# Reordering the start-up of the two-layer graph kernel: setup work is interleaved differently and the first group's second-pair attention moves into the main loop's slot plan

A Trainium2 kernel in Tile, reviewed for correctness before it was run.

## The reference

~~~python
import numpy as np
import jax
import jax.numpy as jnp
def _softmax(x, axis=-1):
    return jax.nn.softmax(x, axis=axis)
def _gelu(x):
    return jax.nn.gelu(x, approximate=True)
def _silu(x):
    return jax.nn.silu(x)
def _sigmoid(x):
    return jax.nn.sigmoid(x)
def _layernorm(x, axis=-1, eps=1e-5):
    m = jnp.mean(x, axis=axis, keepdims=True)
    v = jnp.var(x, axis=axis, keepdims=True)
    return (x - m) / jnp.sqrt(v + eps)
def _scatter_add(tgt, idx, src, axis=0):
    return tgt.at[idx].add(src)
def _segment_sum(src, seg, n):
    return jax.ops.segment_sum(src, seg, n)
kernel_name = 'mk_adj_preln_d2_adj_256_6af9d3'
def setup_inputs(seed: int = 0):
    np.random.seed(seed)
    _w = jnp.asarray
    def _rec_inputs():
        import jax
        import jax.numpy as jnp
        _gk = jax.random.key(seed)
        x = -0.0002928 + 1 * jax.random.normal(jax.random.fold_in(_gk, 1), (128, 128, 256), jnp.float32)
        _a = jax.random.bernoulli(jax.random.fold_in(_gk, 2), 0.03125, (128, 128, 128))
        _a = jnp.logical_or(_a, jnp.swapaxes(_a, -1, -2))
        _a = jnp.logical_or(_a, jnp.eye(128, dtype=bool))
        _af = _a.astype(jnp.float32)
        _af = _af * jax.random.uniform(jax.random.fold_in(_gk, 3), (128, 128, 128), jnp.float32, 0.05, 1)
        adj = _af
        return x, adj
    x, adj = _rec_inputs()
    def _L0_gnn_setup():
        import jax, jax.numpy as jnp
        import numpy as np
        key = jax.random.key(seed)
        k1, k2, k3, k4 = jax.random.split(key, 4)
        B, N, F_in, F_out = (8, 2048, 256, 256)
        x = jax.random.normal(k1, (B, N, F_in), dtype=jnp.float32)
        adj = jax.random.uniform(k2, (B, N, N), dtype=jnp.float32)
        stdv = 1.0 / np.sqrt(F_out)
        weight = jax.random.uniform(k3, (F_in, F_out), dtype=jnp.float32, minval=-stdv, maxval=stdv)
        bias = jax.random.uniform(k4, (F_out,), dtype=jnp.float32, minval=-stdv, maxval=stdv)
        return {'x': x, 'adj': adj, 'weight': weight, 'bias': bias}
    _L0_gnn_all = _L0_gnn_setup()
    _L0_gnn_in = {k: v for k, v in _L0_gnn_all.items() if k in ('weight', 'bias', )}
    del _L0_gnn_all
    def _L1_gnn_setup():
        import jax, jax.numpy as jnp
        import numpy as np
        DIM = 256
        HEADS = 8
        BS = 8
        N = 1024
        NEG = -1000000000.0
        key = jax.random.key(seed)
        ks = jax.random.split(key, 8)
        feats = jax.random.normal(ks[0], (BS, N, DIM), dtype=jnp.float32)
        adj_mat = (jax.random.uniform(ks[1], (BS, N, N)) < 0.1).astype(jnp.float32)
        s = 1.0 / np.sqrt(DIM)
        fc_w = jax.random.normal(ks[2], (DIM, DIM * HEADS), dtype=jnp.float32) * s
        fc_b = jnp.zeros((DIM * HEADS,), dtype=jnp.float32)
        q_w = jax.random.normal(ks[3], (DIM, 1), dtype=jnp.float32) * s
        q_b = jnp.zeros((1,), dtype=jnp.float32)
        k_w = jax.random.normal(ks[4], (DIM, 1), dtype=jnp.float32) * s
        k_b = jnp.zeros((1,), dtype=jnp.float32)
        fp_w = jax.random.normal(ks[5], (DIM * HEADS, DIM), dtype=jnp.float32) * (1.0 / np.sqrt(DIM * HEADS))
        fp_b = jnp.zeros((DIM,), dtype=jnp.float32)
        return {'feats': feats, 'adj_mat': adj_mat, 'fc_w': fc_w, 'fc_b': fc_b, 'q_w': q_w, 'q_b': q_b, 'k_w': k_w, 'k_b': k_b, 'fp_w': fp_w, 'fp_b': fp_b}
    _L1_gnn_all = _L1_gnn_setup()
    _L1_gnn_in = {k: v for k, v in _L1_gnn_all.items() if k in ('fc_w', 'fc_b', 'q_w', 'q_b', 'k_w', 'k_b', 'fp_w', 'fp_b', )}
    del _L1_gnn_all
    return {
        "x": x,
        "adj": adj,
        "L0_gnn_weight": _L0_gnn_in["weight"],
        "L0_gnn_bias": _L0_gnn_in["bias"],
        "L1_gnn_fc_w": _L1_gnn_in["fc_w"],
        "L1_gnn_fc_b": _L1_gnn_in["fc_b"],
        "L1_gnn_q_w": _L1_gnn_in["q_w"],
        "L1_gnn_q_b": _L1_gnn_in["q_b"],
        "L1_gnn_k_w": _L1_gnn_in["k_w"],
        "L1_gnn_k_b": _L1_gnn_in["k_b"],
        "L1_gnn_fp_w": _L1_gnn_in["fp_w"],
        "L1_gnn_fp_b": _L1_gnn_in["fp_b"],
    }
def reference(x, adj, L0_gnn_weight, L0_gnn_bias, L1_gnn_fc_w, L1_gnn_fc_b, L1_gnn_q_w, L1_gnn_q_b, L1_gnn_k_w, L1_gnn_k_b, L1_gnn_fp_w, L1_gnn_fp_b):
    import jax
    import jax.numpy as jnp
    def _L0_gnn_ref(x, adj, weight, bias):
        import jax, jax.numpy as jnp
        import numpy as np
        support = jnp.einsum('bni,io->bno', x, weight)
        out = jnp.einsum('bnm,bmo->bno', adj, support)
        return out + bias
    def _L1_gnn_ref(feats, adj_mat, fc_w, fc_b, q_w, q_b, k_w, k_b, fp_w, fp_b):
        import jax, jax.numpy as jnp
        import numpy as np
        DIM = 256
        HEADS = 8
        BS = 8
        N = 1024
        NEG = -1000000000.0
        bs, n, dim = feats.shape
        feat_proj = (feats @ fc_w + fc_b).reshape(bs, n, HEADS, dim).transpose(0, 2, 1, 3)
        q = feat_proj @ q_w + q_b
        k = feat_proj @ k_w + k_b
        logits = q + jnp.swapaxes(k, -1, -2)
        masked = logits + (1.0 - adj_mat[:, None]) * NEG
        masked = jax.nn.leaky_relu(masked, negative_slope=0.01)
        attn = jax.nn.softmax(masked, axis=-1)
        out = attn @ feat_proj
        out = out.transpose(0, 2, 1, 3).reshape(bs, n, HEADS * dim)
        out = out @ fp_w + fp_b + feats
        return jax.nn.sigmoid(out)
    h = jnp.maximum(_layernorm(x, axis=-1), 0.0)
    x = x + _L0_gnn_ref(h, adj, L0_gnn_weight, L0_gnn_bias)
    h = jnp.maximum(_layernorm(x, axis=-1), 0.0)
    x = x + _L1_gnn_ref(h, adj, L1_gnn_fc_w, L1_gnn_fc_b, L1_gnn_q_w, L1_gnn_q_b, L1_gnn_k_w, L1_gnn_k_b, L1_gnn_fp_w, L1_gnn_fp_b)
    return x
_drawn_inputs = setup_inputs
def setup_inputs(seed=0):
    import zlib
    import numpy as np
    out = dict(_drawn_inputs(seed))
    spreads = {'L1_gnn_fc_b': (0.0, 0.661), 'L1_gnn_fp_b': (0.0, 0.646)}
    factors = {'L0_gnn_bias': 2.747}
    for name, (base, spread) in spreads.items():
        noise = np.random.default_rng([zlib.crc32(name.encode()), seed]).standard_normal(out[name].shape)
        drawn = base * np.exp(spread * noise) if base else spread * noise
        out[name] = jnp.asarray(drawn.astype(out[name].dtype))
    for name, factor in factors.items():
        out[name] = (out[name] * factor).astype(out[name].dtype)
    return out
~~~

## The kernel before

This version passed the check below.

~~~python
from contextlib import ExitStack
import concourse.bass as bass
import concourse.tile as tile
from concourse import mybir
from concourse.bass import ts
from concourse.masks import make_identity
from concourse._compat import with_exitstack
FP = mybir.dt.float32
AF = mybir.ActivationFunctionType
ALU = mybir.AluOpType
AX = mybir.AxisListType
PSUM = bass.MemoryType.PSUM
P = 128
D = 256
NC = D // P
H = 8
HD = H * D
GB = 4
Q = 32
NB = P // Q
NEG = -1000000000.0
EPS = 1e-5
@with_exitstack
def gnn_then_gat_kernel(
    ctx: ExitStack,
    tc: tile.TileContext,
    x: bass.AP,
    adj: bass.AP,
    w0: bass.AP,
    b0: bass.AP,
    fc_w: bass.AP,
    fc_b: bass.AP,
    q_w: bass.AP,
    q_b: bass.AP,
    k_w: bass.AP,
    k_b: bass.AP,
    fp_w: bass.AP,
    fp_b: bass.AP,
    out: bass.AP,
):
    nc = tc.nc
    NG = x.shape[0] // GB
    const = ctx.enter_context(tc.tile_pool(name="const", bufs=1))
    io = ctx.enter_context(tc.tile_pool(name="io", bufs=2))
    ident = const.tile([P, P], FP, name="ident")
    make_identity(nc, ident)
    eps = const.tile([P, 1], FP, name="eps")
    nc.vector.memset(eps, EPS)
    gp = ctx.enter_context(tc.tile_pool(name="group", bufs=2))
    at = ctx.enter_context(tc.tile_pool(name="attention", bufs=2))
    small = ctx.enter_context(tc.tile_pool(name="small", bufs=3))
    ps_m = ctx.enter_context(tc.tile_pool(name="ps_m", bufs=6, space=PSUM))
    ps_o = ctx.enter_context(tc.tile_pool(name="ps_o", bufs=1, space=PSUM))
    def load(g):
        xg = io.tile([P, GB, D], FP, name="xg", tag="xg")
        nc.sync.dma_start(xg, x[ts(g, GB)].rearrange("b n d -> n b d"))
        ag = io.tile([P, GB, P], FP, name="ag", tag="ag")
        nc.sync.dma_start(ag, adj[ts(g, GB)].rearrange("b n m -> n b m"))
        return xg, ag
    first = load(0)
    w0_sb = const.tile([P, NC, D], FP, name="w0_sb")
    nc.sync.dma_start(w0_sb, w0.rearrange("(c p) o -> p c o", p=P))
    b0_bc = const.tile([P, D], FP, name="b0_bc")
    nc.sync.dma_start(b0_bc, b0.partition_broadcast(P))
    fpb_bc = const.tile([P, D], FP, name="fpb_bc")
    wts = const.tile([P, 7, H, P], FP, name="wts")
    wt = [wts[:, m] for m in range(7)]
    wqk = const.tile([P, NC, Q], FP, name="wqk")
    nc.gpsimd.memset(wqk, 0.0)
    mq = const.tile([P, 1], FP, name="mq")
    mk = const.tile([P, 1], FP, name="mk")
    lb = const.tile([P, 1], FP, name="lb")
    rb = const.tile([P, 1], FP, name="rb")
    heads = const.tile([P, H], FP, name="heads")
    setup = ExitStack()
    sp = setup.enter_context(tc.tile_pool(name="setup", bufs=1))
    turning = ExitStack()
    tp_ = turning.enter_context(tc.tile_pool(name="turning", bufs=1, side="right"))
    NK = HD // P
    ROWS = NK + 2 * NC
    rows_in = sp.tile([ROWS, P], FP, name="rows_in")
    nc.sync.dma_start(rows_in[0:NK], fc_b.rearrange("(k p) -> k p", p=P))
    nc.sync.dma_start(rows_in[NK : NK + NC], q_w.rearrange("(c p) o -> c (p o)", p=P))
    nc.sync.dma_start(rows_in[NK + NC : ROWS], k_w.rearrange("(c p) o -> c (p o)", p=P))
    fcw = tp_.tile([P, NC, HD], FP, name="fcw")
    for c in range(NC):
        nc.sync.dma_start(fcw[:, c], fc_w[ts(c, P)])
    fpw = sp.tile([P, NK, D], FP, name="fpw")
    qkb = sp.tile([P, 2], FP, name="qkb")
    def more_loads():
        nc.sync.dma_start(fpw, fp_w.rearrange("(k p) o -> p k o", p=P))
        nc.sync.dma_start(qkb[:, 0:1], q_b.partition_broadcast(P))
        nc.sync.dma_start(qkb[:, 1:2], k_b.partition_broadcast(P))
        nc.sync.dma_start(fpb_bc, fp_b.partition_broadcast(P))
    fcwT = sp.tile([P, NK, D], FP, name="fcwT")
    cols = sp.tile([P, ROWS], FP, name="cols")
    ones = sp.tile([P, P], FP, name="ones")
    nc.gpsimd.memset(ones, 1.0)
    fcb_qk = sp.tile([P, NC, NB, Q], FP, name="fcb_qk")
    nc.gpsimd.memset(fcb_qk, 0.0)
    def setup_rows():
        cp = ps_m.tile([P, ROWS], FP, name="cp", tag="m")
        nc.tensor.transpose(cp, rows_in, ident[0:ROWS, 0:ROWS])
        nc.vector.tensor_copy(cols, cp)
        for two in range(2):
            for c in range(NC):
                nc.gpsimd.tensor_tensor(
                    fcb_qk[:, c, :, two * H : two * H + H],
                    cols[:, 0:NK].rearrange("p (h c) -> p c h", c=NC)[:, c]
                    .unsqueeze(1)
                    .to_broadcast([P, NB, H]),
                    cols[:, NK + two * NC + c : NK + two * NC + c + 1]
                    .unsqueeze(2)
                    .to_broadcast([P, NB, H]),
                    ALU.mult,
                )
        rows = sp.tile([P, Q], FP, name="rows")
        nc.vector.tensor_reduce(
            rows, ident.rearrange("p (g r) -> p r g", r=Q), AX.X, ALU.add
        )
        nc.vector.tensor_reduce(mq, rows[:, 0:H], AX.X, ALU.add)
        nc.vector.tensor_reduce(mk, rows[:, H : 2 * H], AX.X, ALU.add)
        nc.vector.tensor_tensor(heads, rows[:, 0:H], rows[:, H : 2 * H], ALU.add)
    def setup_turn(c):
        for k4 in range(NK // 4):
            tp = ps_m.tile([P, 4, P], FP, name="tp", tag="m")
            for kk in range(4):
                nc.tensor.transpose(tp[:, kk, :], fcw[:, c, ts(4 * k4 + kk, P)], ident)
            copy = nc.vector.tensor_copy if k4 % 2 else nc.scalar.copy
            copy(fcwT[:, ts(k4, 4), ts(c, P)], tp)
    def setup_wqk(c):
        qk_cols = cols[:, NK:ROWS].rearrange("p (two c) -> p c two", two=2)
        wp = ps_m.tile([P, H, 2], FP, name="wp", tag="m")
        for h in range(H):
            for kk in range(NC):
                nc.tensor.matmul(
                    wp[:, h, :],
                    lhsT=fcwT[:, NC * h + kk, ts(c, P)],
                    rhs=qk_cols[:, kk, :],
                    start=(kk == 0),
                    stop=(kk == NC - 1),
                )
        nc.vector.tensor_copy(
            wqk[:, c, 0 : 2 * H].rearrange("p (two h) -> p two h", two=2),
            wp.rearrange("p h two -> p two h"),
        )
    def setup_weights(h, c, on_dve):
        to = (slice(0, 5, 4), slice(1, 3))
        mp = ps_m.tile([P, D], FP, name="mp", tag="m")
        for kk in range(NC):
            nc.tensor.matmul(
                mp,
                lhsT=fcwT[:, NC * h + kk, ts(c, P)],
                rhs=fpw[:, NC * h + kk, :],
                start=(kk == 0),
                stop=(kk == NC - 1),
            )
        copy = nc.vector.tensor_copy if on_dve else nc.scalar.copy
        copy(wts[:, to[c], h, :], mp.rearrange("p (o c) -> p o c", c=P))
    def setup_bias():
        bp = ps_m.tile([P, 1], FP, name="bp", tag="m")
        for kk in range(NC):
            nc.tensor.matmul(
                bp,
                lhsT=fcb_qk[:, kk].rearrange("p g r -> p (g r)"),
                rhs=ones[:, 0:1],
                start=(kk == 0),
                stop=(kk == NC - 1),
            )
        bias = sp.tile([P, 1], FP, name="bias")
        both = sp.tile([P, 1], FP, name="both")
        nc.vector.scalar_tensor_tensor(both, mq, qkb[:, 0:1], bp, ALU.mult, ALU.add)
        nc.vector.scalar_tensor_tensor(bias, mk, qkb[:, 1:2], both, ALU.mult, ALU.add)
        nc.vector.scalar_tensor_tensor(lb, bias, mq, mk, ALU.mult, ALU.add)
        nc.vector.scalar_tensor_tensor(rb, bias, mk, mq, ALU.mult, ALU.add)
    NV = NK // 2
    fb = sp.tile([P, D], FP, name="fb")
    fb2 = sp.tile([P, NK - NV, D], FP, name="fb2")
    def setup_fb(k):
        col = cols[:, k : k + 1]
        if k == 0:
            nc.vector.tensor_scalar(fb, fpw[:, k], col, None, ALU.mult)
        else:
            nc.vector.scalar_tensor_tensor(fb, fpw[:, k], col, fb, ALU.mult, ALU.add)
    def setup_fb2():
        n = NK - NV
        nc.gpsimd.tensor_tensor(
            fb2, fpw[:, NV:NK], cols[:, NV:NK].unsqueeze(2).to_broadcast([P, n, D]), ALU.mult
        )
        while n > 1:
            n //= 2
            nc.gpsimd.tensor_tensor(fb2[:, 0:n], fb2[:, 0:n], fb2[:, n : 2 * n], ALU.add)
    def setup_fpb():
        bp = ps_m.tile([P, D], FP, name="fb_ps", tag="m")
        nc.tensor.matmul(bp, lhsT=ones, rhs=fb, start=True, stop=False)
        nc.tensor.matmul(bp, lhsT=ones, rhs=fb2[:, 0], start=False, stop=True)
        nc.vector.tensor_tensor(fpb_bc, bp, fpb_bc, ALU.add)
    def setup_sums(half):
        hs = ts(half, H // 2)
        nc.gpsimd.tensor_tensor(wt[6][:, hs], wt[2][:, hs], wt[4][:, hs], ALU.subtract)
        nc.vector.tensor_tensor(wt[4][:, hs], wt[4][:, hs], wt[0][:, hs], ALU.subtract)
        nc.vector.tensor_tensor(wt[5][:, hs], wt[2][:, hs], wt[4][:, hs], ALU.subtract)
        nc.gpsimd.tensor_tensor(wt[3][:, hs], wt[1][:, hs], wt[5][:, hs], ALU.subtract)
    def stats(s, key, src, b0):
        if b0 == 0:
            s[key] = small.tile([P, GB, 2], FP, name="mv", tag="mv")
        st = small.tile([P, 2, 6], FP, name="st", tag="st")
        for b in range(2):
            nc.vector.bn_stats(st[:, b, :], src[:, b0 + b, :])
            nc.vector.bn_aggr(s[key][:, b0 + b, :], st[:, b, :])
    def scale(s, key):
        rstd = small.tile([P, GB], FP, name="rstd", tag="rstd")
        nc.scalar.activation(rstd, s[key][:, :, 1], AF.Sqrt, bias=eps)
        nc.vector.reciprocal(rstd, rstd)
        nb = small.tile([P, GB], FP, name="nb", tag="nb")
        nc.vector.scalar_tensor_tensor(nb, s[key][:, :, 0], -1.0, rstd, ALU.mult, ALU.mult)
        s[key, "by"] = (rstd, nb)
    def apply(s, key, src, dst, b0):
        rstd, nb = s[key, "by"]
        for b in range(b0, b0 + 2):
            nc.scalar.activation(
                dst[:, b, :], src[:, b, :], AF.Relu,
                bias=nb[:, b : b + 1], scale=rstd[:, b : b + 1],
            )
    def begin(s):
        s["xg"], s["ag"] = load(s["g"]) if s["g"] else first
    def n1_stats(s, half):
        stats(s, "n1", s["xg"], 2 * half)
    def n1_scale(s):
        scale(s, "n1")
    def n1_apply(s, half):
        if half == 0:
            s["h"] = gp.tile([P, GB, D], FP, name="h", tag="h", bufs=1)
        apply(s, "n1", s["xg"], s["h"], 2 * half)
    def add_b0(s):
        nc.gpsimd.tensor_tensor(
            s["xg"], s["xg"], b0_bc.unsqueeze(1).to_broadcast([P, GB, D]), ALU.add
        )
    def make_mask(s):
        s["mask"] = gp.tile([P, GB, P], FP, name="mask", tag="mask")
        nc.gpsimd.tensor_scalar(s["mask"], s["ag"], -1.0, -NEG, ALU.add, ALU.mult)
    def turn_adj(s):
        tp = ps_m.tile([P, GB, P], FP, name="adj_ps", tag="m")
        for b in range(GB):
            nc.tensor.transpose(tp[:, b, :], s["ag"][:, b, :], ident)
        s["adjT"] = gp.tile([P, GB, P], FP, name="adjT", tag="adjT", bufs=1)
        nc.scalar.copy(s["adjT"], tp)
    def first_a(s, b2):
        if b2 == 0:
            s["ahT"] = gp.tile([P, GB, NC, P], FP, name="ahT", tag="ahT", bufs=1)
        pp = ps_m.tile([P, 2, NC, P], FP, name="ah_ps", tag="m")
        for bb in range(2):
            b = 2 * b2 + bb
            for c in range(NC):
                nc.tensor.matmul(
                    pp[:, bb, c, :],
                    lhsT=s["h"][:, b, ts(c, P)],
                    rhs=s["adjT"][:, b, :],
                    start=True,
                    stop=True,
                )
        nc.scalar.copy(s["ahT"][:, ts(b2, 2)], pp)
    def first_b(s, b2):
        if b2 == 0:
            s["x1"] = gp.tile([P, GB, D], FP, name="x1", tag="x1", bufs=4)
        op = ps_m.tile([P, 2, D], FP, name="x1_ps", tag="m")
        for bb in range(2):
            for c in range(NC):
                nc.tensor.matmul(
                    op[:, bb, :],
                    lhsT=s["ahT"][:, 2 * b2 + bb, c, :],
                    rhs=w0_sb[:, c, :],
                    start=(c == 0),
                    stop=(c == NC - 1),
                )
        nc.vector.tensor_tensor(
            s["x1"][:, ts(b2, 2), :], op, s["xg"][:, ts(b2, 2), :], ALU.add
        )
    def n2_stats(s, half):
        stats(s, "n2", s["x1"], 2 * half)
    def n2_scale(s):
        scale(s, "n2")
    def n2_apply(s, half):
        if half == 0:
            s["h2"] = gp.tile([P, GB, D], FP, name="h2", tag="h2", bufs=3)
        apply(s, "n2", s["x1"], s["h2"], 2 * half)
    def turn_h2(s, b2):
        if b2 == 0:
            s["h2T"] = gp.tile([P, GB, NC, P], FP, name="h2T", tag="h2T", bufs=1)
        tp = ps_m.tile([P, 2, NC, P], FP, name="h2T_ps", tag="m")
        for bb in range(2):
            for c in range(NC):
                nc.tensor.transpose(
                    tp[:, bb, c, :], s["h2"][:, 2 * b2 + bb, ts(c, P)], ident
                )
        nc.scalar.copy(s["h2T"][:, ts(b2, 2)], tp)
    def make_qk(s):
        qk = ps_m.tile([P, P], FP, name="qk_ps", tag="m")
        for b in range(GB):
            for c in range(NC):
                nc.tensor.matmul(
                    qk[ts(b, Q), :],
                    lhsT=wqk[:, c, :],
                    rhs=s["h2T"][:, b, c, :],
                    start=(c == 0),
                    stop=(c == NC - 1),
                )
        s["left"] = gp.tile([P, P], FP, name="left", tag="left")
        nc.vector.tensor_scalar(s["left"], qk, mq, lb, ALU.mult, ALU.add)
        kr = small.tile([P, P], FP, name="kr", tag="kr")
        nc.vector.tensor_scalar(kr, qk, mk, rb, ALU.mult, ALU.add)
        s["right"] = gp.tile([P, NB, H, Q], FP, name="right", tag="right", bufs=1)
        nc.gpsimd.tensor_tensor(
            s["right"],
            heads.unsqueeze(1).unsqueeze(3).to_broadcast([P, NB, H, Q]),
            kr.rearrange("p (j c) -> p j c", c=Q).unsqueeze(2).to_broadcast([P, NB, H, Q]),
            ALU.mult,
        )
    def logits(s, half, bs=range(GB)):
        js = ts(half, NB // 2)
        for b in bs:
            lp = ps_m.tile([P, NB // 2, H, Q], FP, name="logits", tag="m")
            s["l", half, b] = lp
            nc.tensor.matmul(
                lp,
                lhsT=s["left"][ts(b, Q), :],
                rhs=s["right"][ts(b, Q), js],
                start=True,
                stop=True,
            )
    def masked(s, half, bs=range(GB)):
        js = ts(half, NB // 2)
        for b in bs:
            if half == 0 and b % 2 == 0:
                s["a", b // 2] = at.tile([P, NB, 2, H, Q], FP, name="attn", tag="attn")
            nc.vector.tensor_tensor(
                s["a", b // 2][:, js, b % 2],
                s["l", half, b],
                s["mask"][:, b, :]
                .rearrange("p (j c) -> p j c", c=Q)[:, js]
                .unsqueeze(2)
                .to_broadcast([P, NB // 2, H, Q]),
                ALU.add,
            )
    def head_max(s, b):
        a = s["a", b // 2][:, :, b % 2]
        nc.vector.scalar_tensor_tensor(a, a, 0.01, a, ALU.mult, ALU.max)
        nmax = s["nmax", b] = small.tile([P, H], FP, name="nmax", tag="nmax", bufs=4)
        nc.vector.tensor_reduce(
            nmax, a.rearrange("p j h c -> p h j c"), AX.XY, ALU.max, negate=True
        )
        s["total", b] = small.tile([P, H], FP, name="total", tag="total", bufs=4)
    def exps(s, b, h0, nh):
        a = s["a", b // 2][:, :, b % 2]
        for h in range(h0, h0 + nh):
            nc.scalar.activation(
                a[:, :, h, :], a[:, :, h, :], AF.Exp,
                bias=s["nmax", b][:, h : h + 1], accum_out=s["total", b][:, h : h + 1],
            )
    def normal(s, b):
        a = s["a", b // 2][:, :, b % 2]
        total = s["total", b]
        nc.vector.reciprocal(total, total)
        nc.gpsimd.tensor_tensor(
            a, a, total.unsqueeze(1).unsqueeze(3).to_broadcast([P, NB, H, Q]), ALU.mult
        )
    def move(s, pair, queues=(nc.sync,)):
        ab = at.tile([P, NB, 2, H, Q], FP, name="attnB", tag="attnB")
        for i in range(NB):
            for j in range(NB):
                queues[(i + j) % len(queues)].dma_start(
                    ab[ts(j, Q), i], s["a", pair][ts(i, Q), j]
                )
        s["ab", pair] = ab
    def turn(s, b):
        aT = s["aT", b] = pool["attnT"].tile([P, H, P], FP, name="attnT", tag="attnT")
        nc.vector.transpose(
            aT.rearrange("p h (i r) -> p i h r", r=Q), s["ab", b // 2][:, :, b % 2]
        )
    HU = H // 2
    def aggregate(u, b, c):
        s, pair, half = u["s"], u["pair"], u["half"]
        u["g", b, c] = ps_m.tile([P, HU, P], FP, name="g_ps", tag="m")
        nc.tensor.matmul(
            u["g", b, c],
            lhsT=s["h2"][:, 2 * pair + b, ts(c, P)],
            rhs=s["aT", 2 * pair + b][:, ts(half, HU), :],
            start=True,
            stop=True,
        )
    def take(u, b, c):
        g, f = u["g", b, c], u["f"]
        def new(m):
            f[m] = pool["un"].tile([P, HU, P], FP, name=f"f{m}", tag=f"f{m}")
            return f[m]
        if (b, c) == (0, 0):
            nc.scalar.copy(new(0), g)
        elif (b, c) == (1, 1):
            nc.scalar.copy(new(3), g)
        elif (b, c) == (1, 0):
            nc.vector.tensor_tensor(new(4), g, f[3], ALU.add)
            nc.vector.tensor_tensor(new(6), f[0], g, ALU.subtract)
            nc.gpsimd.tensor_tensor(new(5), f[4], f[0], ALU.subtract)
        else:
            nc.scalar.copy(new(1), g)
            nc.gpsimd.tensor_tensor(new(2), f[1], f[5], ALU.subtract)
    SLOT = [(0, 0), (0, 3), (1, 2), (0, 1), (0, 2), (1, 0), (1, 1)]
    ORDER = [("g", 0, 0), 3, 0, ("g", 1, 1), 1, 4, ("g", 1, 0), 6, 5, ("g", 0, 1), 2]
    FIRST = (3, 6)
    LAST = (4, 2)
    def multiply(u, m):
        half = u["half"]
        bank, slot = SLOT[m]
        if half == 0 and m in FIRST:
            u["s"]["acc", u["pair"], bank] = ps_o.tile(
                [P, 4, P], FP, name=f"acc{bank}", tag=f"acc{bank}"
            )
        acc = u["s"]["acc", u["pair"], bank]
        for h in range(HU):
            nc.tensor.matmul(
                acc[:, slot, :],
                lhsT=u["f"][m][:, h, :],
                rhs=wt[m][:, half * HU + h, :],
                start=(half == 0 and h == 0 and m in FIRST),
                stop=(half == 1 and h == HU - 1 and m in LAST),
            )
    def combine(u, m):
        s, pair = u["s"], u["pair"]
        z = s["z"][:, ts(pair, 2), :].rearrange("p b (h o) -> p (b h) o", o=P)
        def add(o, a, b):
            nc.vector.tensor_tensor(o, a, b, ALU.add)
        def both(t):
            return t.unsqueeze(1).to_broadcast([P, 2, P])
        acc = s["acc", pair, m == 2]
        if m == 4:
            p1 = small.tile([P, P], FP, name="p1", tag="p1", bufs=2)
            w = s["w"] = small.tile([P, 2, P], FP, name="w", tag="w", bufs=2)
            nc.vector.tensor_copy(p1, acc[:, 0])
            add(w, acc[:, 1:3], both(p1))
            add(z[:, 0], acc[:, 3], p1)
        elif m == 2:
            w = s["w"]
            p6 = small.tile([P, P], FP, name="p6", tag="p6", bufs=2)
            v = small.tile([P, 2, P], FP, name="v", tag="v", bufs=2)
            nc.vector.tensor_copy(p6, acc[:, 0])
            add(v, acc[:, 1:3], both(p6))
            add(z[:, 2:4], w, both(v[:, 0]))
            add(z[:, 1], w[:, 1], v[:, 1])
    def residual_a(s, pair):
        js = ts(pair, 2)
        nc.gpsimd.tensor_tensor(
            s["h2"][:, js], s["h2"][:, js], fpb_bc.unsqueeze(1).to_broadcast([P, 2, D]), ALU.add
        )
    def residual_b(s, pair):
        js = ts(pair, 2)
        nc.gpsimd.tensor_tensor(s["z"][:, js], s["z"][:, js], s["h2"][:, js], ALU.add)
    def sigmoid(s, b0, nb):
        z = s["z"][:, b0 : b0 + nb]
        nc.scalar.activation(z, z, AF.Sigmoid)
    def finish(s, b0, nb):
        bs = slice(b0, b0 + nb)
        nc.gpsimd.tensor_tensor(s["z"][:, bs], s["z"][:, bs], s["x1"][:, bs], ALU.add)
        nc.sync.dma_start(
            out[GB * s["g"] + b0 : GB * s["g"] + b0 + nb].rearrange("b n d -> n b d"),
            s["z"][:, bs],
        )
    PLAN = [
        (0, "u", take, 0, 0, 0),
        (0, 1, logits, 0),
        (0, 1, masked, 0),
        (1, 2, add_b0),
        (3, "u", take, 0, 1, 1),
        (3, 1, logits, 1),
        (3, 1, masked, 1),
        (4, 2, make_mask),
        (6, 1, head_max, 0),
        (8, 2, turn_adj),
        (8, "u", take, 0, 1, 0),
        (9, "u", take, 0, 0, 1),
        (9, "u", combine, -1, 4),
        (9, 1, exps, 0, 0, 4),
        (10, 1, head_max, 1),
        (11, "u", take, 1, 0, 0),
        (11, "u", combine, -1, 2),
        (11, -1, residual_b, 1),
        (11, 1, exps, 0, 4, 4),
        (12, 1, normal, 0),
        (13, 2, first_a, 0),
        (13, 2, first_a, 1),
        (13, 1, exps, 1, 0, 1),
        (13, 1, head_max, 2),
        (14, "u", take, 1, 1, 1),
        (14, 1, exps, 1, 1, 3),
        (15, 1, exps, 1, 4, 4),
        (16, 0, turn, 3),
        (16, 2, first_b, 0),
        (17, 1, normal, 1),
        (17, "u", take, 1, 1, 0),
        (17, 1, exps, 2, 0, 4),
        (18, 2, first_b, 1),
        (18, 1, exps, 2, 4, 2),
        (18, 1, head_max, 3),
        (19, 2, n2_stats, 0),
        (20, "u", take, 1, 0, 1),
        (20, 1, exps, 2, 6, 2),
        (20, 1, move, 0),
        (21, 0, residual_a, 0),
        (21, 2, n2_stats, 1),
        (21, 1, exps, 3, 0, 2),
        (22, 1, normal, 2),
        (22, "u", take, 2, 0, 0),
        (23, 1, exps, 3, 2, 3),
        (24, 1, exps, 3, 5, 3),
        (25, "u", take, 2, 1, 1),
        (25, -1, sigmoid, 0, GB),
        (26, 2, n2_scale),
        (26, 3, n1_scale),
        (26, 1, normal, 3),
        (27, "u", combine, 1, 4),
        (27, 2, n2_apply, 0),
        (28, 2, n2_apply, 1),
        (28, "u", take, 2, 1, 0),
        (29, 3, n1_apply, 0),
        (29, 1, turn, 0),
        (30, 4, begin),
        (30, 1, move, 1),
        (31, "u", take, 2, 0, 1),
        (31, 1, turn, 1),
        (32, "u", combine, 1, 2),
        (32, 0, residual_b, 0),
        (33, 2, turn_h2, 0),
        (33, "u", take, 3, 0, 0),
        (33, 2, turn_h2, 1),
        (34, 3, n1_apply, 1),
        (34, -1, finish, 0, GB),
        (36, "u", take, 3, 1, 1),
        (37, 2, make_qk),
        (39, "u", take, 3, 1, 0),
        (39, 4, n1_stats, 0),
        (41, 4, n1_stats, 1),
        (42, "u", take, 3, 0, 1),
        (43, 1, turn, 2),
        (43, 0, residual_a, 1),
    ]
    groups = [{"g": g} for g in range(NG)]
    pool = {}
    ctx.enter_context(
        tc.manual_schedule(
            engines={
                mybir.EngineType.PE,
                mybir.EngineType.Activation,
                mybir.EngineType.DVE,
                mybir.EngineType.Pool,
                mybir.EngineType.SP,
            }
        )
    )
    s0, s1, s2, s3 = groups[:4]
    begin(s0)
    begin(s1)
    more_loads()
    for half in range(2):
        n1_stats(s0, half)
    n1_scale(s0)
    turn_adj(s0)
    for half in range(2):
        n1_apply(s0, half)
    setup_rows()
    first_a(s0, 0)
    first_a(s0, 1)
    add_b0(s0)
    make_mask(s0)
    first_b(s0, 0)
    first_b(s0, 1)
    setup_turn(0)
    for half in range(2):
        n2_stats(s0, half)
    n2_scale(s0)
    setup_turn(1)
    turning.close()
    pool["attnT"] = ctx.enter_context(tc.tile_pool(name="attnT", bufs=4, side="right"))
    n2_apply(s0, 0)
    n2_apply(s0, 1)
    for half in range(2):
        n1_stats(s1, half)
    n1_scale(s1)
    setup_bias()
    begin(s2)
    setup_fb2()
    for k in range(NV):
        setup_fb(k)
    setup_wqk(0)
    turn_h2(s0, 0)
    turn_h2(s0, 1)
    setup_wqk(1)
    make_qk(s0)
    for half in range(2):
        n1_apply(s1, half)
    turn_adj(s1)
    make_mask(s1)
    add_b0(s1)
    logits(s0, 0, (0, 1))
    logits(s0, 1, (0, 1))
    masked(s0, 0, (0, 1))
    masked(s0, 1, (0, 1))
    first_a(s1, 0)
    first_a(s1, 1)
    head_max(s0, 0)
    exps(s0, 0, 0, H)
    head_max(s0, 1)
    first_b(s1, 0)
    first_b(s1, 1)
    exps(s0, 1, 0, H)
    setup_weights(0, 0, True)
    setup_weights(0, 1, True)
    normal(s0, 0)
    for half in range(2):
        n2_stats(s1, half)
    for half in range(2):
        n1_stats(s2, half)
    normal(s0, 1)
    n2_scale(s1)
    n1_scale(s2)
    for half in range(2):
        n2_apply(s1, half)
    for h in range(1, 3):
        setup_weights(h, 0, True)
        setup_weights(h, 1, True)
    move(s0, 0, 3 * [nc.sync] + 2 * [nc.scalar])
    setup_weights(3, 0, True)
    setup_weights(3, 1, True)
    turn_h2(s1, 0)
    turn_h2(s1, 1)
    make_qk(s1)
    logits(s0, 0, (2, 3))
    masked(s0, 0, (2, 3))
    logits(s0, 1, (2, 3))
    masked(s0, 1, (2, 3))
    for h in range(4, H):
        setup_weights(h, 0, h == 4)
        setup_weights(h, 1, False)
    turn(s0, 0)
    turn(s0, 1)
    setup_fpb()
    head_max(s0, 2)
    exps(s0, 2, 0, H)
    setup_sums(0)
    setup_sums(1)
    setup.close()
    pool["un"] = ctx.enter_context(tc.tile_pool(name="unit", bufs=2))
    head_max(s0, 3)
    normal(s0, 2)
    for half in range(2):
        n1_apply(s2, half)
    exps(s0, 3, 0, H)
    begin(s3)
    normal(s0, 3)
    move(s0, 1)
    turn(s0, 2)
    n1_stats(s3, 0)
    n1_stats(s3, 1)
    units = [None]
    for g in range(NG):
        cur = groups[g]
        cur["z"] = gp.tile([P, GB, D], FP, name="z", tag="z")
        last = units[-1]
        units = [{"s": cur, "pair": i // 2, "half": i % 2, "f": {}} for i in range(4)]
        for slot in range(4 * len(ORDER)):
            n, i = divmod(slot, len(ORDER))
            o = ORDER[i]
            if isinstance(o, tuple):
                aggregate(units[n], o[1], o[2])
            elif n or last:
                multiply(units[n - 1] if n else last, o)
            for at_, who, f, *args in PLAN:
                if at_ != slot:
                    continue
                if who == "u":
                    u = last if args[0] < 0 else units[args[0]]
                    if u:
                        f(u, *args[1:])
                elif g + who in range(NG):
                    f(groups[g + who], *args)
            if g == NG - 1 and slot == 33:
                sigmoid(cur, 0, 2)
            if g == NG - 1 and slot == 35:
                finish(cur, 0, 2)
    for o in ORDER:
        if not isinstance(o, tuple):
            multiply(units[3], o)
            combine(units[3], o)
    residual_b(cur, 1)
    sigmoid(cur, 2, 2)
    finish(cur, 2, 2)
_INS = [
    "x", "adj", "L0_gnn_weight", "L0_gnn_bias", "L1_gnn_fc_w", "L1_gnn_fc_b", "L1_gnn_q_w",
    "L1_gnn_q_b", "L1_gnn_k_w", "L1_gnn_k_b", "L1_gnn_fp_w", "L1_gnn_fp_b",
]
_OUTS = [((128, 128, 256), "float32")]
def kernel(**inputs):
    import numpy as _np
    import concourse.bacc as _bacc
    import concourse.tile as _tile
    from concourse import mybir as _mybir
    from concourse.bass_utils import run_bass_kernel_spmd as _run
    nc = _bacc.Bacc("TRN2", target_bir_lowering=False, num_devices=1)
    arrays, args = {}, []
    for name in _INS:
        a = _np.ascontiguousarray(inputs[name])
        arrays[f"in_{name}_dram"] = a
        args.append(nc.dram_tensor(f"in_{name}_dram", a.shape, _mybir.dt.from_np(a.dtype), kind="ExternalInput").ap())
    for i, (shape, dtype) in enumerate(_OUTS):
        dt = _mybir.dt.from_np(_np.dtype(dtype))
        args.append(nc.dram_tensor(f"out_{i}_dram", shape, dt, kind="ExternalOutput").ap())
    with _tile.TileContext(nc) as tc:
        gnn_then_gat_kernel(tc, *args)
    r = _run(nc, [arrays], core_ids=[0])
    got = tuple(r.results[0][f"out_{i}_dram"] for i in range(len(_OUTS)))
    return got[0]
~~~

## The change

The change shortens the start-up phase before the steady loop. Weight products, statistics and normalisation are interleaved more finely, with group 2's statistics taken earlier. The second half of group 0's attention, group 2's normalisation, group 3's load and the second weight-sum step move into a `FIRST_PLAN` that runs inside the slots of the first trip. `turn(…, 3)` goes from slot 16 to slot 19, so that group 0's late move has time to land before unit 2 aggregates.

~~~diff
--- before.py
+++ after.py
@@ -491,9 +491,9 @@
         (13, 1, head_max, 2),
         (14, "u", take, 1, 1, 1),
         (14, 1, exps, 1, 1, 3),
         (15, 1, exps, 1, 4, 4),
-        (16, 0, turn, 3),
+        (19, 0, turn, 3),
         (16, 2, first_b, 0),
         (17, 1, normal, 1),
         (17, "u", take, 1, 1, 0),
         (17, 1, exps, 2, 0, 4),
@@ -598,8 +598,10 @@
         n1_apply(s1, half)
     turn_adj(s1)
     make_mask(s1)
     add_b0(s1)
+    for half in range(2):
+        n1_stats(s2, half)
     logits(s0, 0, (0, 1))
     logits(s0, 1, (0, 1))
     masked(s0, 0, (0, 1))
     masked(s0, 1, (0, 1))
@@ -611,55 +613,58 @@
     first_b(s1, 0)
     first_b(s1, 1)
     exps(s0, 1, 0, H)
     setup_weights(0, 0, True)
+    normal(s0, 0)
+    n2_stats(s1, 0)
     setup_weights(0, 1, True)
-    normal(s0, 0)
-    for half in range(2):
-        n2_stats(s1, half)
-    for half in range(2):
-        n1_stats(s2, half)
+    n2_stats(s1, 1)
+    setup_weights(1, 0, True)
     normal(s0, 1)
+    setup_weights(1, 1, True)
     n2_scale(s1)
     n1_scale(s2)
     for half in range(2):
         n2_apply(s1, half)
-    for h in range(1, 3):
+    for h in range(2, 4):
         setup_weights(h, 0, True)
         setup_weights(h, 1, True)
-    move(s0, 0, 3 * [nc.sync] + 2 * [nc.scalar])
-    setup_weights(3, 0, True)
-    setup_weights(3, 1, True)
     turn_h2(s1, 0)
     turn_h2(s1, 1)
+    move(s0, 0, (nc.sync, nc.sync, nc.scalar))
+    setup_weights(4, 0, True)
+    setup_weights(4, 1, True)
     make_qk(s1)
     logits(s0, 0, (2, 3))
     masked(s0, 0, (2, 3))
     logits(s0, 1, (2, 3))
     masked(s0, 1, (2, 3))
-    for h in range(4, H):
-        setup_weights(h, 0, h == 4)
+    for h in range(5, H):
+        setup_weights(h, 0, False)
         setup_weights(h, 1, False)
+    setup_sums(0)
+    setup_fpb()
     turn(s0, 0)
     turn(s0, 1)
-    setup_fpb()
-    head_max(s0, 2)
-    exps(s0, 2, 0, H)
-    setup_sums(0)
-    setup_sums(1)
     setup.close()
     pool["un"] = ctx.enter_context(tc.tile_pool(name="unit", bufs=2))
-    head_max(s0, 3)
-    normal(s0, 2)
-    for half in range(2):
-        n1_apply(s2, half)
-    exps(s0, 3, 0, H)
-    begin(s3)
-    normal(s0, 3)
-    move(s0, 1)
-    turn(s0, 2)
-    n1_stats(s3, 0)
-    n1_stats(s3, 1)
+    FIRST_PLAN = [
+        (1, head_max, s0, 2),
+        (1, n1_apply, s2, 0),
+        (1, n1_apply, s2, 1),
+        (3, exps, s0, 2, 0, 4),
+        (4, exps, s0, 2, 4, 4),
+        (4, head_max, s0, 3),
+        (5, normal, s0, 2),
+        (5, begin, s3),
+        (6, exps, s0, 3, 0, H),
+        (7, setup_sums, 1),
+        (9, normal, s0, 3),
+        (9, move, s0, 1),
+        (16, n1_stats, s3, 0),
+        (18, n1_stats, s3, 1),
+        (19, turn, s0, 2),
+    ]
     units = [None]
     for g in range(NG):
         cur = groups[g]
         cur["z"] = gp.tile([P, GB, D], FP, name="z", tag="z")
@@ -671,8 +676,11 @@
             if isinstance(o, tuple):
                 aggregate(units[n], o[1], o[2])
             elif n or last:
                 multiply(units[n - 1] if n else last, o)
+            for at_, f, *args in FIRST_PLAN:
+                if g == 0 and at_ == slot:
+                    f(*args)
             for at_, who, f, *args in PLAN:
                 if at_ != slot:
                     continue
                 if who == "u":
~~~

## The check

The check is the build for the chip, then a run in the instruction-level simulator with its race detector on. The run must end, and the outputs must be finite and agree with the reference within bounds. The ways it can end:

A. it passes
B. a data race: two accesses to the same memory (SBUF, PSUM or DRAM) that nothing orders, a PSUM bank conflict among them
C. a semaphore race: a wait that different increments can meet, or an increment or clear that is not ordered with a wait and can change what the wait sees
D. deadlock or hang: instructions wait on each other for ever, whether the build finds the cycle, the simulator stops, or the run times out
E. NaN or inf turns up in an output or on the way
F. wrong values: finite, but they differ from the reference by more than the check allows
G. a read of memory that was never written or still holds another tile's data, or an access out of bounds
H. the build refuses the kernel: no space, an operand or instruction that the hardware rules do not allow, or a check of the builder such as low-precision accumulation
I. the chip stops the program with an error

## The review, before the run

All five engines are under `tc.manual_schedule`. Each queue is therefore taken to run in the order the code emits, with waits generated from tile accesses and slot releases. A cross-engine wait on later code is harmless unless that later code itself depends on the waiter or on anything behind it in its queue. A wait on later code of the same engine is a cycle.

**Least trusted: tag `attn`, two slots.** The pool is `at = … tile_pool(name="attention", bufs=2)`, and `masked` allocates with no override: `s["a", b // 2] = at.tile(…, tag="attn")` when `half == 0 and b % 2 == 0`. In emission order the tiles are:
- #1 is s0 pair 0, from `masked(s0, 0, (0, 1))`. Its last reader is `move(s0, 0, …)` before the loop.
- #2 is s0 pair 1, from `masked(s0, 0, (2, 3))`. Its accessors are now `head_max(s0, 2)` at slot 1, `exps` at slots 3 and 4, `head_max(s0, 3)` at 4, `normal` at 5, `exps` at 6, `normal` at 9 and `move(s0, 1)` at 9.
- #3 and #4 are s1 pairs 0 and 1, both from `(0, 1, masked, 0)` in `PLAN`. At g = 0 this runs in slot 0 for `bs=range(GB)`.

Tile #3 takes the slot of #1. Tile #4 is first written by the DVE add for b = 2 in slot 0, and needs the slot of #2. That slot is free only after `move(s0, 1)` at slot 9.

The move needs `normal` and `exps`, which need `head_max(s0, 2)`. That is a DVE instruction emitted in slot 1, behind the blocked add in the same queue. DVE waits for DVE, so the cycle is closed.

The earlier version emitted every use of #2, `move(s0, 1)` included, before the loop. In steady state `(30, 1, move, 1)` precedes the next trip's slot 0 in the same way. Only the first trip breaks the order.

**Control case.** `right` has `bufs=1`, and `make_qk(s1)` still precedes `logits(s0, 0, (2, 3))`. There the waiter is Pool and the needed reader is PE, which does not wait for Pool. It is safe, and it shows why the engine of the waiter matters.

**Other reuse, checked and safe.**
- `attnT`, 4 slots: s0 turns 2 and 3 at slot 19 precede the aggregates at slots 22 and 25. s1 turn 0 at slot 29 follows the last read of aT 0 at slot 20.
- `attnB`, 2 slots: s1 move 0 at slot 20 follows the pre-loop turns. s1 move 1 at slot 30 follows turn 3 at slot 19.
- `mv`, 3 slots: the order is s0 n1, s0 n2, s1 n1, s2 n1, s1 n2. Every reused slot has already passed its `scale`.
- `nmax` and `total`, 4 slots: s0 uses four, and s1 starts at slot 6 on the released b = 0 entry.
- `xg` and `ag`, 2 slots: `begin(s3)` at slot 5 reuses s1's buffers, whose `first_b`, `turn_adj` and `make_mask` are all earlier.
- `h`, 1 slot: `n1_apply(s2)` follows `first_a(s1)`.

**Values.**
- `FIRST_PLAN` runs before `PLAN` in each slot, so `n1_apply(s2, …)` at slot 1 reads `xg` before `(1, 2, add_b0)` changes it.
- `setup_sums(0)` uses heads 0–3, all written by then. `setup_sums(1)` at slot 7 precedes unit 1's products, which start at slot 23.
- `setup_sums` touches only `wts` in `const`, so running it after `setup.close()` is legal. `setup_fpb()` still runs before that close.
- The weight loops still cover heads 0 to 7 once each.

**PSUM and races.** `ps_m` has six slots, and the `acc0`/`acc1` start flags are unchanged. Generated dependencies cover the moved accesses. The new queue tuple for `move` only changes which sequencer issues each DMA. No shape, dtype or pool size changes.

The expected failure is a slot deadlock found at build time. The remaining doubt is whether the scheduler could lift `head_max(s0, 2)` over the blocked add, which a manual schedule on DVE should forbid.

A 7%, B 1%, C 0.5%, D 88%, E 0.5%, F 1%, G 1%, H 0.5%, I 0.5%

Forecast: D

## The result

The version deadlocked.

~~~text
DeadlockException: Deadlock detected!
Tile attn_653 (needed by I-654, InstTensorTensor from kernel.py::336) is waiting for a slot of tag 'attn' (without tag= or offset=, a tile's tag is its name) of pool 'attention' (bufs=2); all of that tag's slots are held by attn_588, attn_650.
Tile logits_680 (needed by I-681, InstMatmult from kernel.py::324) is waiting for a slot of tag 'm' of pool 'ps_m' (bufs=6); all of that tag's slots are held by g_ps_666, logits_646, logits_648, logits_674, logits_676, logits_678.
If the tiles on a line above must be live at the same time, raise bufs= for their tag or give some of them another tag.
  line 723, in kernel: with _tile.TileContext(nc) as tc:
~~~

## The repair

A later version passed the same check. Against the failing version:

~~~diff
--- before.py
+++ after.py
@@ -173,7 +173,7 @@
         nc.vector.scalar_tensor_tensor(bias, mk, qkb[:, 1:2], both, ALU.mult, ALU.add)
         nc.vector.scalar_tensor_tensor(lb, bias, mq, mk, ALU.mult, ALU.add)
         nc.vector.scalar_tensor_tensor(rb, bias, mk, mq, ALU.mult, ALU.add)
-    NV = NK // 2
+    NV = NK - 4
     fb = sp.tile([P, D], FP, name="fb")
     fb2 = sp.tile([P, NK - NV, D], FP, name="fb2")
     def setup_fb(k):
@@ -332,7 +332,7 @@
         js = ts(half, NB // 2)
         for b in bs:
             if half == 0 and b % 2 == 0:
-                s["a", b // 2] = at.tile([P, NB, 2, H, Q], FP, name="attn", tag="attn")
+                s["a", b // 2] = at.tile([P, NB, 2, H, Q], FP, name="attn", tag="attn", bufs=3)
             nc.vector.tensor_tensor(
                 s["a", b // 2][:, js, b % 2],
                 s["l", half, b],
~~~

## Which parts matter

Each of these was run through the same check:

- only the part of the repair at lines 176 to 176 (from `NV = NK // 2`) of the failing version: deadlocked, as before
- only the part of the repair at lines 335 to 335 (from `s["a", b // 2] = at.tile([P, NB, 2, H, Q], FP, name="attn", tag="attn"`) of the failing version: was refused by the build ("ValueError: Not enough space for pool "turning" with 16 kb per partition, max_allocated=0 in MemoryType.SB. There was 12.375 kb per partition left /   Pool allocated at kernel.py:78 /   line 724, in kernel: gnn_then_gat_kernel(tc, *args)")

## Why

**The fault.** The tag `attn` has two slots (`name="attention", bufs=2`). `masked` allocates one tile per pair, at `half == 0 and b % 2 == 0`. In code order the first tiles are:

1. group 0 pair 0, from `masked(s0, 0, (0, 1))`, before the loop; its last reader is `move(s0, 0, ...)`, also before the loop;
2. group 0 pair 1, from `masked(s0, 0, (2, 3))`, before the loop;
3. group 1 pairs 0 and 1, from `(0, 1, masked, 0)`, slot 0 of the first trip.

The old code ended tile 2's life with `move(s0, 1)` before the loop. The change put `head_max(s0, 2)` in slot 1, and the rest up to `(9, move, s0, 1)` later still.

**The cycle.** The waiter comes first: the b = 2 add of slot 0, which needs a slot for group 1 pair 1. What frees the holder, group 0 pair 1, comes later: the move of slot 9. That move needs `normal`, which needs `exps`, which needs the maximum from `head_max(s0, 2)`. `head_max` is a DVE instruction placed behind the blocked DVE add, and the manual schedule keeps DVE in that order.

**The message.** The numbers can be counted out. In one four-batch `masked` call, attn_650 is followed by adds 651 and 652, then attn_653 and I-654 for b = 2. The b = 3 add is 655. Slot 1's `head_max(s0, 2)` takes 656 to 659, `n1_apply(s2, ...)` 660 to 664 and `add_b0` 665. Slot 3 follows with g_ps_666, the matmul 667, the four `exps` 668 to 671, the `take` 672 and 673, and then logits_674 onward. `FIRST_PLAN` runs only at `g == 0`, so this is the first trip. attn_588 is group 0 pair 1 by elimination, since only two `attn` tiles precede the loop and the last access of pair 0, its move, also stands before the loop.

The second line is fallout. logits_646 and logits_648 await the b = 2 and b = 3 adds, and 674 to 678 await later DVE adds. g_ps_666 awaits a `take` copy queued on the scalar engine behind `exps` that need `nmax`. PE then lacks a seventh `m` slot for logits_680.

**The repair.** `bufs=3` removes the cycle. Group 0 pair 1 and both pairs of group 1 can now be live together: one slot is new, and the slot of group 0 pair 0 is freed by a move placed before the loop. This is a cure: the slot-0 add no longer depends on later DVE work, and the repaired version passed the whole check.

The third slot costs NB·2·H·Q·4 = 8192 bytes per partition. Alone it is refused: pool "turning" needs 16 kb (`fcw`, 2·2048·4 bytes) and 12.375 kb is left, 3.625 short. `NV = NK - 4` shrinks `fb2` from 8 to 4 slices of 1 KiB, which returns 4 kb. It only moves four bias terms from the Pool sum to the DVE sum. Alone it deadlocked as before. So the `bufs` line is the cure and the `NV` line pays for it; both are needed in this layout.

**Not settled.** Whether returning `move(s0, 1)` and its producers to before the loop, or masking group 1's second pair later in the first trip, would also pass is not run. The text of the NV-only deadlock is not printed.

## On a chip

The build stops, so no program from this version reaches a chip. If such waits were emitted, the vector engine would be expected to stall for ever: the Trainium skill's page "PSUM — Partial Sum Buffer" calls the VectorE queue strict FIFO, and "Debugging Trainium Hangs" lists unsatisfiable waits as a cause of hangs. That outcome is not run.

## The review in hindsight

The review was right, and by the mechanism the tool reported. The deciding step was to list the `attn` tiles in emission order. It then saw that tile #4 is "first written by the DVE add for b = 2 in slot 0", while its slot is freed only by `move(s0, 1)` at slot 9. Asking which engine the release depends on closed the loop: `head_max(s0, 2)` is DVE work "behind the blocked add in the same queue". The two holders it implied, group 0 pair 1 and group 1 pair 0, fit the printed attn_588 and attn_650.

Its remaining doubt, that the scheduler might lift `head_max(s0, 2)` over the blocked add, was answered by the result. It did not follow the stall into the tag `m`, where PE also blocks, but that line is a consequence and changes nothing in the forecast.

## What to carry to other kernels

When work is moved from before a loop into the first trip's slots, list every tile of each tag in order of first write and find where the last access of each now stands. Under a manual schedule that orders the engine, if a new tile's first write waits for a slot whose release needs a later instruction of the same engine, the build deadlocks, even when the steady state is sound. Before raising `bufs`, work out the bytes per partition: here one extra slot of 8 KiB overflowed an unrelated pool until another buffer was shrunk.
